# A change to a kernel

A Trainium2 kernel in Tile for eight cores. Each change is traced through the code before it is run; then its result is given, and at the end why.

## The inputs

From the reference program:

~~~python
kernel_name = 'mk_recurrent_d1_jaxref_r8_3e0b0f'
~~~

The reference program's inputs, by name, type and shape, before any split over the cores:

~~~text
L0_attn_x: bfloat16 [8, 512, 128]
L0_attn_Wq: bfloat16 [128, 128]
L0_attn_Wk: bfloat16 [128, 128]
L0_attn_Wv: bfloat16 [128, 128]
L0_attn_Wo: bfloat16 [128, 128]
L0_attn_compressibility: bfloat16 [16, 1, 1]
L0_attn_phase_threshold: bfloat16 [16, 1, 1]
L0_ffn_norm1_w: bfloat16 [128]
L0_ffn_norm2_w: bfloat16 [128]
L0_ffn_wq: bfloat16 [128, 128]
L0_ffn_wk: bfloat16 [128, 128]
L0_ffn_wv: bfloat16 [128, 128]
L0_ffn_wo: bfloat16 [128, 128]
L0_ffn_router_w: bfloat16 [128, 8]
L0_ffn_sh_gate: bfloat16 [128, 256]
L0_ffn_sh_up: bfloat16 [128, 256]
L0_ffn_sh_down: bfloat16 [256, 128]
L0_ffn_e_gate: bfloat16 [8, 128, 256]
L0_ffn_e_up: bfloat16 [8, 128, 256]
L0_ffn_e_down: bfloat16 [8, 256, 128]
~~~

## The kernel

This version passes the check below. Lines that stand in the diff are not repeated here, as marked.

~~~python
import numpy as np
import ml_dtypes
import concourse.bass as bass
import concourse.tile as tile
from concourse import mybir
F32 = mybir.dt.float32
BF = mybir.dt.bfloat16
F16 = mybir.dt.float16
AF = mybir.ActivationFunctionType
OP = mybir.AluOpType
AX = mybir.AxisListType
RSQ8 = 8.0**-0.5
def input_shard_spec():
    return {"L0_attn_x": (("core_a", "core_b", "hbm"), None, None)}
# ... lines 15 to 23 stand in the diff
    selA = np.zeros((16, 4, 128), np.float32)
    for g in range(2):
        for pp in range(128):
            i, b, r = pp // 32, (pp % 32) // 16, pp % 16
            h = 4 * i + 2 * g + b
            if r < 8:
                selA[h, 2 * g, pp] = 1.0
            elif r == 8:
                selA[h, 2 * g + 1, pp] = 1.0
    f32 = np.concatenate([maskB, maskA, oneA, iota, ident], axis=1).astype(np.float32)
# ... lines 34 to 40 stand in the diff
    nc = tc.nc
    out = outs[0]
    cf_np, sA_np, cb_np, sE_np = _consts()
    cf_d = nc.inline_tensor(cf_np, name="consts_f")
    sA_d = nc.inline_tensor(sA_np, name="consts_sa")
    cb_d = nc.inline_tensor(cb_np, name="consts_b")
    sE_d = nc.inline_tensor(sE_np, name="consts_se")
    I = {k[3:]: v[tuple(slice(None) for _ in v.shape)] for k, v in ins.items()}
# ... lines 49 to 61 stand in the diff
        nc.scalar.dma_start(out=cb[:], in_=cb_d[:, :])
        wA = sb("wA", [128, 4, 128], BF)
        small = sb("small", [128, 4], BF)
        nc.scalar.dma_start(out=small[0:16, 2:3], in_=I["attn_compressibility"].rearrange("h a b -> h (a b)"))
        nc.sync.dma_start(out=wA[:, 0, :], in_=I["attn_Wq"][:, :])
        nc.scalar.dma_start(out=small[0:16, 3:4], in_=I["attn_phase_threshold"].rearrange("h a b -> h (a b)"))
        nc.sync.dma_start(out=wA[:, 1, :], in_=I["attn_Wk"][:, :])
        nc.scalar.preload_act_table_set("natural_log_exp_and_others")
        selA = sb("selA", [16, 512])
        nc.sync.dma_start(out=selA[:], in_=sA_d[:, :])
        cf = sb("cf", cf_np.shape)
        nc.sync.dma_start(out=cf[:], in_=cf_d[:, :])
        wB = sb("wB", [128, 4, 128], BF)
        nc.gpsimd.dma_start(out=wA[:, 2, :], in_=I["attn_Wv"][:, :])
        nc.gpsimd.dma_start(out=wB[:, 0, :], in_=I["ffn_wq"][:, :])
        nc.sync.dma_start(out=wB[:, 1, :], in_=I["ffn_wk"][:, :])
        nc.sync.dma_start(out=small[:, 0:1], in_=I["ffn_norm1_w"].unsqueeze(1))
        nc.sync.dma_start(out=wB[:, 2, :], in_=I["ffn_wv"][:, :])
        nc.sync.dma_start(out=wA[:, 3, :], in_=I["attn_Wo"][:, :])
        nc.sync.dma_start(out=wB[:, 3, :], in_=I["ffn_wo"][:, :])
        nc.sync.dma_start(out=small[:, 1:2], in_=I["ffn_norm2_w"].unsqueeze(1))
        rw = sb("rw", [128, 8], BF)
        nc.sync.dma_start(out=rw[:], in_=I["ffn_router_w"][:, :])
        selE = sb("selE", [8, 1024], BF)
        nc.sync.dma_start(out=selE[:], in_=sE_d[:, :])
        gw = sb("gw", [128, 9, 256], BF)
        uw = sb("uw", [128, 9, 256], BF)
        dw = sb("dw", [128, 9, 2, 128], BF)
        nc.sync.dma_start(out=gw[:, 8, :], in_=I["ffn_sh_gate"][:, :])
        nc.sync.dma_start(out=uw[:, 8, :], in_=I["ffn_sh_up"][:, :])
        nc.sync.dma_start(out=dw[:, 8], in_=I["ffn_sh_down"].rearrange("(f p) d -> p f d", p=128))
        for h in range(2):
            es = slice(4 * h, 4 * h + 4)
            nc.sync.dma_start(out=gw[:, es, :], in_=I["ffn_e_gate"][es].rearrange("e d f -> d e f"))
            nc.sync.dma_start(out=uw[:, es, :], in_=I["ffn_e_up"][es].rearrange("e d f -> d e f"))
            nc.sync.dma_start(
# ... lines 98 to 107 stand in the diff
        nc.gpsimd.memset(wqA[:].bitcast(F32), 0.0)
        nc.gpsimd.memset(wkA[:].bitcast(F32), 0.0)
        vA = sb("vA", [128, 16, 2, 96], BF)
        vB = sb("vB", [128, 16, 2, 96], F16)
        for v in (vA, vB):
            nc.gpsimd.memset(v[:, :, :, 16:48].bitcast(F32), 0.0)
            for mh in range(2):
                nc.gpsimd.memset(v[:, :, mh, :].rearrange("p a (m c) -> p a m c", c=48)[:, :, :, 8:16], 1.0)
        st = sb("st", [128, 4, 6])
        mv = sb("mv", [128, 4, 2])
        for t in range(4):
            nc.vector.bn_stats(st[:, t, :], x[:, t, :])
        for t in range(4):
            nc.vector.bn_aggr(mv[:, t, :], st[:, t, :])
        vv = sb("vv", [128, 2, 4])
        nc.vector.tensor_scalar(vv[:, 0, :], mv[:, :, 1], 1e-5, None, op0=OP.add)
        nc.vector.tensor_scalar(vv[:, 1, :], mv[:, :, 1], 1.0 + 1e-6, 1e-11, op0=OP.mult, op1=OP.add)
        lv = sb("lv", [128, 2, 4])
        nc.scalar.activation(lv[:], vv[:], AF.Ln)
        rr = sb("rr", [128, 2, 4])
        nc.scalar.activation(rr[:], lv[:], AF.Exp, scale=-0.5)
        rA, rB = rr[:, 0, :], rr[:, 1, :]
        xn = sb("xn", [128, 4, 128], BF)
        hn = sb("hn", [128, 4, 128])
        xn32 = sb("xn32", [128, 4, 128])
        for t in range(4):
            nc.vector.tensor_scalar(xn[:, t, :], x[:, t, :], mv[:, t, 0:1], rA[:, t : t + 1], op0=OP.subtract, op1=OP.mult)
        sv = sb("sv", [16, 8])
        nc.scalar.activation(sv[:, 0:1], small[0:16, 2:3], AF.Abs)
        nc.scalar.activation(sv[:, 1:2], sv[:, 0:1], AF.Exp, scale=-1.0)
        nc.scalar.activation(sv[:, 2:3], sv[:, 1:2], AF.Ln, bias=1.0)
        nc.vector.tensor_scalar(sv[:, 3:4], small[0:16, 2:3], 0.0, 1e-6, op0=OP.max, op1=OP.add)
        nc.vector.tensor_tensor(sv[:, 4:5], sv[:, 2:3], sv[:, 3:4], op=OP.add)
# ... lines 141 to 453 stand in the diff
                    for f in range(2):
                        nc.tensor.matmul(pu[:, 256 * f : 256 * f + 256], lhsT=uw[:, e, 128 * f : 128 * f + 128], rhs=src, start=True, stop=True)
                    sg = wrk.tile([128, 512], BF, tag="sg", name="sg", bufs=4)
# ... lines 457 to 471 stand in the diff
~~~

## The check

Each version is built for the chip and then run in the instruction-level simulator with its race detector on. The run must end, and the outputs must be finite and agree with the reference within bounds. A version can fail by a data race, a semaphore race, a deadlock, NaN or inf, wrong values, a read of memory that it has not written, or a refusal by the build. The simulator fills memory that was never written with NaN and refuses most reads of bytes that still belong to an earlier tile. Tile gives a tile its slot at its first write; tiles of one tag take their slots in the order in which the code first writes them, while other ready work may be reordered; a deadlock over slots is found when the kernel is built.

## Change 1, to the kernel above

~~~diff
--- before.py
+++ after.py
@@ -15,9 +15,9 @@
 def _consts():
     p = np.arange(128)
     ident = np.eye(128, dtype=np.float32)
-    negmask = -(p[:, None] <= p[None, :]).astype(np.float32)
+    causal = (p[:, None] <= p[None, :]).astype(np.float32)
     rep = (p % 32) // 8
-    maskB = np.stack([rep % 2, rep // 2], axis=1).astype(np.float32)
+    maskB = np.stack([rep == 2, rep == 1, np.where(p % 32 // 2 == 12, -1.0, 0.0)], axis=1).astype(np.float32)
     maskA = (((p[:, None] % 32) // 16 == np.arange(2)[None, :]) & (p[:, None] % 16 < 8)).astype(np.float32)
     oneA = (((p[:, None] % 32) // 16 == np.arange(2)[None, :]) & (p[:, None] % 16 == 8)).astype(np.float32)
     iota = np.tile(np.arange(8, dtype=np.float32)[None, :], (128, 1))
@@ -34,7 +34,7 @@
     selE = np.zeros((8, 8, 128), np.float32)
     for e in range(8):
         selE[e, e, :] = 1.0
-    bf = np.concatenate([ident, negmask, negmask], axis=1)
+    bf = np.concatenate([ident, causal, causal], axis=1)
     b16 = ml_dtypes.bfloat16
     return f32, selA.reshape(16, 512), bf.astype(b16), selE.reshape(8, 1024).astype(b16)
 def kernel(tc, ins, outs):
@@ -49,13 +49,15 @@
     with (
         tc.sbuf_pool(name="cst", bufs=1) as cst,
         tc.sbuf_pool(name="wrk", bufs=2) as wrk,
-        tc.psum_pool(name="pss", bufs=2) as pss,
-        tc.psum_pool(name="psw", bufs=4) as psw,
+        tc.psum_pool(name="pss", bufs=3) as pss,
+        tc.psum_pool(name="psa", bufs=1) as psa,
     ):
         def sb(name, shape, dt=F32):
             return cst.tile(list(shape), dt, name=name)
-        def pw(shape=(128, 512), dt=F32):
-            return psw.tile(list(shape), dt, tag="w", name="w")
+        def ps2(dt=F32):
+            return pss.tile([128, 2, 512 if dt == F32 else 1024], dt, tag="s", name="s")
+        def bankof(tag, shape=(128, 512), dt=F32):
+            return psa.tile(list(shape), dt, tag=tag, name=tag)
         x = sb("x", [128, 4, 128], BF)
         nc.sync.dma_start(out=x[:], in_=I["attn_x"][0].rearrange("(p t) d -> p t d", t=4))
         cb = sb("cb", cb_np.shape, BF)
@@ -98,10 +100,10 @@
                 out=dw[:, es].rearrange("p e f d -> p (e f) d"),
                 in_=I["ffn_e_down"][es].rearrange("e (f p) d -> p (e f) d", p=128),
             )
-        maskB, maskA, oneA, iota = cf[:, 0:2], cf[:, 2:4], cf[:, 4:6], cf[:, 6:14]
-        identf = cf[:, 14:142]
-        identb, negmask = cb[:, 0:128], cb[:, 128:384]
-        mhalf = sb("mhalf", [128, 4])
+        maskB, oneB, maskA, oneA, iota = cf[:, 0:2], cf[:, 2:3], cf[:, 3:5], cf[:, 5:7], cf[:, 7:15]
+        identf = cf[:, 15:143]
+        identb, causal = cb[:, 0:128], cb[:, 128:384]
+        mhalf = sb("mhalf", [128, 2])
         nc.gpsimd.memset(mhalf[:], -0.5)
         wqA = sb("wqA", [128, 2, 128], BF)
         wkA = sb("wkA", [128, 2, 128], BF)
@@ -141,313 +143,335 @@
         nc.vector.reciprocal(sv[:, 5:6], sv[:, 4:5])
         nc.vector.tensor_scalar(sv[:, 6:7], sv[:, 5:6], RSQ8, None, op0=OP.mult)
         nc.vector.scalar_tensor_tensor(sv[:, 7:8], small[0:16, 3:4], -1.0, sv[:, 5:6], op0=OP.mult, op1=OP.mult)
-        ptw = pw((128, 512), BF)
+        ptw = ps2(BF)
         for n in range(2):
-            nc.tensor.transpose(ptw[:, 128 * n : 128 * n + 128], wA[:, n, :], identb)
+            nc.tensor.transpose(ptw[:, 0, 128 * n : 128 * n + 128], wA[:, n, :], identb)
         for n, dst in enumerate((wqA, wkA)):
-            src = ptw[:, 128 * n : 128 * n + 128].rearrange("p (i g c) -> p g i c", i=4, g=2)
+            src = ptw[:, 0, 128 * n : 128 * n + 128].rearrange("p (i g c) -> p g i c", i=4, g=2)
             for g in range(2):
                 d = dst[:, g, :].rearrange("p (c s) -> p c s", s=16)[:, :, 0:8]
                 nc.scalar.activation(d, src[:, g].rearrange("p i (b d) -> p i b d", b=2), AF.Copy)
-        psc = pw((128, 4))
+        pxt = ps2(BF)
+        for t in range(4):
+            nc.tensor.transpose(pxt[:, 0, 128 * t : 128 * t + 128], xn[:, t, :], identb)
+        xT = sb("xT", [128, 512], BF)
+        nc.scalar.activation(xT[:].rearrange("c (p t) -> c t p", t=4), pxt[:, 0, 0:512].rearrange("c (t p) -> c t p", t=4), AF.Copy)
+        psc = ps2()
         for g in range(2):
-            nc.tensor.matmul(psc[:, 2 * g : 2 * g + 1], lhsT=selA[:, 256 * g : 256 * g + 128], rhs=sv[:, 6:7], start=True, stop=True)
-            nc.tensor.matmul(psc[:, 2 * g + 1 : 2 * g + 2], lhsT=selA[:, 256 * g + 128 : 256 * g + 256], rhs=sv[:, 7:8], start=True, stop=True)
+            nc.tensor.matmul(psc[:, 0, 2 * g : 2 * g + 1], lhsT=selA[:, 256 * g : 256 * g + 128], rhs=sv[:, 6:7], start=True, stop=True)
+            nc.tensor.matmul(psc[:, 0, 2 * g + 1 : 2 * g + 2], lhsT=selA[:, 256 * g + 128 : 256 * g + 256], rhs=sv[:, 7:8], start=True, stop=True)
         sbA = sb("sbA", [128, 4])
-        nc.vector.tensor_copy(sbA[:], psc[:])
+        nc.vector.tensor_copy(sbA[:], psc[:, 0, 0:4])
         nrm = sb("nrm", [128, 2])
         nc.gpsimd.tensor_copy(nrm[:, 0:1], small[:, 0:1])
-        pxt = pw((128, 512), BF)
         for t in range(4):
-            nc.tensor.transpose(pxt[:, 128 * t : 128 * t + 128], xn[:, t, :], identb)
-        xT = sb("xT", [128, 512], BF)
-        nc.scalar.activation(xT[:].rearrange("c (p t) -> c t p", t=4), pxt[:].rearrange("c (t p) -> c t p", t=4), AF.Copy)
-        for t in range(4):
-            nc.vector.tensor_scalar(hn[:, t, :], x[:, t, :], mv[:, t, 0:1], rB[:, t : t + 1], op0=OP.subtract, op1=OP.mult)
+            nc.gpsimd.tensor_scalar(hn[:, t, :], x[:, t, :], mv[:, t, 0:1], rB[:, t : t + 1], op0=OP.subtract, op1=OP.mult)
         qA = sb("qA", [128, 2, 512], BF)
         kA = sb("kA", [128, 4, 512], BF)
         def projA(g):
-            pq = pw()
-            nc.tensor.matmul(pq[:], lhsT=wqA[:, g, :], rhs=xT[:], start=True, stop=True)
-            nc.vector.tensor_scalar(qA[:, g, :], pq[:], sbA[:, 2 * g : 2 * g + 1], sbA[:, 2 * g + 1 : 2 * g + 2], op0=OP.mult, op1=OP.add)
-            pk = pw()
-            nc.tensor.matmul(pk[:], lhsT=wkA[:, g, :], rhs=xT[:], start=True, stop=True)
+            pq = ps2()
+            nc.tensor.matmul(pq[:, 0, :], lhsT=wqA[:, g, :], rhs=xT[:], start=True, stop=True)
+            nc.tensor.matmul(pq[:, 1, :], lhsT=wkA[:, g, :], rhs=xT[:], start=True, stop=True)
+            nc.vector.tensor_scalar(qA[:, g, :], pq[:, 0, :], sbA[:, 2 * g : 2 * g + 1], sbA[:, 2 * g + 1 : 2 * g + 2], op0=OP.mult, op1=OP.add)
             for b in range(2):
                 if b == 0 and g == 0:
-                    nc.scalar.activation(kA[:, 2 * g + b, :], pk[:], AF.Identity, bias=oneA[:, b : b + 1], scale=maskA[:, b : b + 1])
+                    nc.scalar.activation(kA[:, 2 * g + b, :], pq[:, 1, :], AF.Identity, bias=oneA[:, b : b + 1], scale=maskA[:, b : b + 1])
                 else:
-                    nc.vector.tensor_scalar(kA[:, 2 * g + b, :], pk[:], maskA[:, b : b + 1], oneA[:, b : b + 1], op0=OP.mult, op1=OP.add)
-        projA(0)
+                    nc.vector.tensor_scalar(kA[:, 2 * g + b, :], pq[:, 1, :], maskA[:, b : b + 1], oneA[:, b : b + 1], op0=OP.mult, op1=OP.add)
         wvo = sb("wvo", [128, 2, 128], BF)
-        for n in range(2):
-            ptv = pw((128, 128), BF)
-            nc.tensor.transpose(ptv[:], wA[:, 2 + n, :], identb)
-            nc.vector.tensor_copy(wvo[:, n, :], ptv[:])
-        pht = pw()
-        for t in range(4):
-            nc.tensor.transpose(pht[:, 128 * t : 128 * t + 128], hn[:, t, :], identf)
         hT = sb("hT", [128, 512], BF)
         hL = sb("hL", [128, 512], BF)
-        nc.vector.tensor_scalar(hT[:], pht[:], nrm[:, 0:1], None, op0=OP.mult)
-        nc.vector.scalar_tensor_tensor(hL[:], pht[:], nrm[:, 0:1], hT[:], op0=OP.mult, op1=OP.subtract)
         wrep = sb("wrep", [128, 2, 4, 4, 4, 8], BF)
-        for m in range(4):
+        nc.gpsimd.memset(wrep[:].rearrange("p n m i r d -> p (n m i) r d")[:, :, 3, :], 0.0)
+        qkB = sb("qkB", [128, 2, 4, 512], BF)
+        def wv_prep():
+            ptv = ps2(BF)
             for n in range(2):
+                nc.tensor.transpose(ptv[:, 0, 128 * n : 128 * n + 128], wA[:, 2 + n, :], identb)
+            nc.vector.tensor_copy(wvo[:].rearrange("p n c -> p (n c)"), ptv[:, 0, 0:256])
+        def h_prep():
+            pht = ps2()
+            for t in range(4):
+                nc.tensor.transpose(pht[:, 0, 128 * t : 128 * t + 128], hn[:, t, :], identf)
+            nc.vector.tensor_scalar(hT[:], pht[:, 0, :], nrm[:, 0:1], None, op0=OP.mult)
+            nc.vector.scalar_tensor_tensor(hL[:], pht[:, 0, :], nrm[:, 0:1], hT[:], op0=OP.mult, op1=OP.subtract)
+        def wrep_prep(n):
+            for m in range(4):
                 src = wB[:, n, :].rearrange("p (i m d) -> p m i d", i=4, m=4)[:, m]
-                nc.gpsimd.tensor_copy(wrep[:, n, m], src.unsqueeze(2).broadcast_to([128, 4, 4, 8]))
+                nc.gpsimd.tensor_copy(wrep[:, n, m, :, 0:3, :], src.unsqueeze(2).broadcast_to([128, 4, 3, 8]))
         def vproj(dst, parts, w):
-            pv = pw()
+            pv = ps2()
             for t in range(4):
                 for n, lhs in enumerate(parts):
-                    nc.tensor.matmul(pv[:, 128 * t : 128 * t + 128], lhsT=lhs[:, 128 * t : 128 * t + 128], rhs=w, start=n == 0, stop=n == len(parts) - 1)
-            src = pv[:].rearrange("p (a h m c) -> p a h m c", a=16, h=2, m=2)
+                    nc.tensor.matmul(pv[:, 0, 128 * t : 128 * t + 128], lhsT=lhs[:, 128 * t : 128 * t + 128], rhs=w, start=n == 0, stop=n == len(parts) - 1)
+            src = pv[:, 0, :].rearrange("p (a h m c) -> p a h m c", a=16, h=2, m=2)
             for mh in range(2):
                 d = dst[:, :, mh, :].rearrange("p a (m c) -> p a m c", c=48)[:, :, :, 0:8]
                 nc.vector.tensor_copy(d, src[:, :, mh])
-        qkB = sb("qkB", [128, 2, 4, 512], BF)
-        def projB(n, m):
-            pq = pw()
-            w = wrep[:, n, m].rearrange("p i r d -> p (i r d)")
-            nc.tensor.matmul(pq[:], lhsT=w, rhs=hT[:], start=True, stop=False)
-            nc.tensor.matmul(pq[:], lhsT=w, rhs=hL[:], start=False, stop=True)
-            hm = wrk.tile([128, 512], BF, tag="hm", name="hm", bufs=3)
-            nc.vector.tensor_scalar(hm[:], pq[:], maskB[:, n : n + 1], None, op0=OP.mult)
-            nc.vector.tensor_tensor(qkB[:, n, m, :], pq[:], hm[:], op=OP.subtract)
+        def projB(m):
+            pq = ps2()
+            for n in range(2):
+                w = wrep[:, n, m].rearrange("p i r d -> p (i r d)")
+                nc.tensor.matmul(pq[:, n, :], lhsT=w, rhs=hT[:], start=True, stop=False)
+                nc.tensor.matmul(pq[:, n, :], lhsT=w, rhs=hL[:], start=False, stop=True)
+            hm = wrk.tile([128, 2, 512], BF, tag="hm", name="hm", bufs=2)
+            nc.vector.tensor_scalar(hm[:, 0, :], pq[:, 0, :], maskB[:, 0:1], None, op0=OP.mult)
+            nc.vector.tensor_scalar(hm[:, 1, :], pq[:, 1, :], maskB[:, 1:2], oneB, op0=OP.mult, op1=OP.add)
+            nc.vector.tensor_tensor(qkB[:, :, m, :], pq[:], hm[:], op=OP.subtract)
         acc = {}
-        def bank(which, mh):
-            if (which, mh) not in acc:
-                acc[which, mh] = pw()
-            return acc[which, mh]
+        def bank(key, tag):
+            if key not in acc:
+                acc[key] = bankof(tag)
+            return acc[key]
         def vsl(v, kt, i, m):
             return v[:, kt * 4 + i, m // 2, 32 * (m % 2) : 32 * (m % 2) + 32]
-        def unitB(m, kt, p):
-            ps = pss.tile([128, 2, 512], F32, tag="s", name="s")
-            for j in range(2):
-                i = 2 * p + j
+        def s_B(hf, m, kt):
+            ps = ps2()
+            for i in (0, 2, 1, 3):
                 r = slice(32 * i, 32 * i + 32)
-                nc.tensor.matmul(ps[:, j, :], lhsT=qkB[r, 1, m, 128 * kt : 128 * kt + 128], rhs=qkB[r, 0, m, :], start=True, stop=True)
-            P = wrk.tile([128, 2, 512], BF, tag="PB", name="PB", bufs=6)
-            nc.scalar.activation(P[:], ps[:], AF.Exp, scale=RSQ8)
-            def av():
-                first, last = (m % 2 == 0 and kt == 0), (m % 2 == 1 and kt == 3)
-                X = bank("B", m // 2)
-                for j in range(2):
-                    i = 2 * p + j
-                    nc.tensor.matmul(X[32 * i : 32 * i + 32, :], lhsT=vsl(vB, kt, i, m), rhs=P[:, j, :], start=first, stop=last, skip_group_check=True)
-            return av
-        def unitA(m, p, kind):
-            g = m // 2
-            n = (512, 512, 256)[kind]
-            ndiag = (128, 256, 128)[kind]
-            pieces = (((0, 0, 0, 512),), ((3, 0, 384, 128), (1, 128, 128, 384)), ((2, 0, 256, 256),))[kind]
-            ps = pss.tile([128, 2, 512], F32, tag="s", name="s")
-            for kt, c, q0, nq in pieces:
+                nc.tensor.matmul(ps[:, i // 2, 256 * (i % 2) : 256 * (i % 2) + 256], lhsT=qkB[r, 1, m, 128 * kt : 128 * kt + 128], rhs=qkB[r, 0, m, 256 * hf : 256 * hf + 256], start=True, stop=True)
+            return ps
+        def act_B(hf, m, kt, ps):
+            P = wrk.tile([128, 4, 256], BF, tag="PB", name="PB", bufs=6)
+            nc.scalar.activation(P[:].rearrange("p a b -> p (a b)"), ps[:].rearrange("p a b -> p (a b)"), AF.Exp, scale=RSQ8)
+            return P
+        def av_B(hf, m, kt, P):
+            first, last = (m % 2 == 0 and kt == 0), (m % 2 == 1 and kt == 3)
+            X = bank(("B", hf), "accB")
+            for i in range(4):
+                nc.tensor.matmul(X[32 * i : 32 * i + 32, 256 * (m // 2) : 256 * (m // 2) + 256], lhsT=vsl(vB, kt, i, m), rhs=P[:, i, :], start=first, stop=last, skip_group_check=True)
+        A_N = (512, 512, 256)
+        A_D = (128, 256, 128)
+        A_P = (((0, 0, 0, 512),), ((3, 0, 384, 128), (1, 128, 128, 384)), ((2, 0, 256, 256),))
+        def s_A(m, p, kind):
+            ps = ps2()
+            for kt, c, q0, nq in A_P[kind]:
                 for j in range(2):
                     i = 2 * p + j
                     r = slice(32 * i, 32 * i + 32)
-                    nc.tensor.matmul(ps[:, j, c : c + nq], lhsT=kA[r, m, 128 * kt : 128 * kt + 128], rhs=qA[r, g, q0 : q0 + nq], start=True, stop=True)
-            T = wrk.tile([128, 2, 512], F32, tag="T", name="T", bufs=6)
-            nc.scalar.activation(T[:, :, 0:n], ps[:, :, 0:n], AF.Tanh)
-            S = wrk.tile([128, 2, 512], F32, tag="S", name="S", bufs=4)
-            sq = nc.vector if kind == 1 and p == 0 else nc.gpsimd
-            sq.tensor_tensor(S[:, :, 0:n], T[:, :, 0:n], T[:, :, 0:n], op=OP.mult)
-            P = wrk.tile([128, 2, 512], BF, tag="PA", name="PA", bufs=8)
-            mk = negmask[:, 0:ndiag].unsqueeze(1).broadcast_to([128, 2, ndiag])
-            nc.vector.scalar_tensor_tensor(P[:, :, 0:ndiag], S[:, :, 0:ndiag], -1.0, mk, op0=OP.add, op1=OP.mult)
-            nc.vector.tensor_scalar(P[:, :, ndiag:n], S[:, :, ndiag:n], -1.0, 1.0, op0=OP.mult, op1=OP.add)
-            def av():
-                X = bank("A", m // 2)
-                for kt, c, q0, nq in pieces:
-                    first = m % 2 == 0 and kt == 0
-                    last = m % 2 == 1 and kt == 2
-                    for j in range(2):
-                        i = 2 * p + j
-                        nc.tensor.matmul(X[32 * i : 32 * i + 32, q0 : q0 + nq], lhsT=vsl(vA, kt, i, m), rhs=P[:, j, c : c + nq], start=first, stop=last, skip_group_check=True)
-            return av
-        def finish(which, mh, Z, eps):
-            X = bank(which, mh)
+                    nc.tensor.matmul(ps[:, j, c : c + nq], lhsT=kA[r, m, 128 * kt : 128 * kt + 128], rhs=qA[r, m // 2, q0 : q0 + nq], start=True, stop=True)
+            return ps
+        def act_A(m, p, kind, ps):
+            n = A_N[kind]
+            T = wrk.tile([128, 2, 512], F32, tag="T", name="T", bufs=12)
+            nc.scalar.activation(T[:, :, 0:n], ps[:, :, 0:n], AF.Sigmoid, scale=2.0)
+            return T
+        def dve_A(m, p, kind, T):
+            n, nd = A_N[kind], A_D[kind]
+            P = wrk.tile([128, 2, 512], BF, tag="PA", name="PA", bufs=12)
+            nc.vector.scalar_tensor_tensor(P[:, :, 0:n], T[:, :, 0:n], -1.0, T[:, :, 0:n], op0=OP.add, op1=OP.mult)
+            mk = causal[:, 0:nd].unsqueeze(1).broadcast_to([128, 2, nd])
+            nc.gpsimd.tensor_tensor(P[:, :, 0:nd], P[:, :, 0:nd], mk, op=OP.mult)
+            return P
+        def av_A(m, p, kind, P):
+            X = bank(("A", m // 2), "accA")
+            for kt, c, q0, nq in A_P[kind]:
+                first = m % 2 == 0 and kt == 0
+                last = m % 2 == 1 and kt == 2
+                for j in range(2):
+                    i = 2 * p + j
+                    nc.tensor.matmul(X[32 * i : 32 * i + 32, q0 : q0 + nq], lhsT=vsl(vA, kt, i, m), rhs=P[:, j, c : c + nq], start=first, stop=last, skip_group_check=True)
+        ZA = sb("ZA", [128, 16, 32], F16)
+        sA = sb("sA", [128, 512])
+        def finish_A(mh):
+            X = bank(("A", mh), "accA")
             TX = wrk.tile([128, 16, 2, 16], F32, tag="TX", name="TX", bufs=2)
             nc.vector.transpose(TX[:].rearrange("p a b c -> p (a b c)"), X[:])
-            den = TX[:, :, :, 8]
-            rc = wrk.tile([128, 16, 2], F32, tag="rc", name="rc", bufs=2)
-            if eps:
-                nc.vector.tensor_scalar(rc[:], den, eps, None, op0=OP.add)
-                den = rc[:]
             rd = wrk.tile([128, 16, 2], F32, tag="rd", name="rd", bufs=2)
-            nc.vector.reciprocal(rd[:], den)
-            zz = Z[:].rearrange("p a (h m d) -> p a h m d", h=2, m=2)[:, :, mh]
+            nc.vector.tensor_scalar(rd[:], TX[:, :, :, 8], -2.5e-7, None, op0=OP.add)
+            nc.vector.reciprocal(rd[:], rd[:])
+            zz = ZA[:].rearrange("p a (h m d) -> p a h m d", h=2, m=2)[:, :, mh]
             nc.vector.tensor_tensor(zz, TX[:, :, :, 0:8], rd[:].unsqueeze(3).broadcast_to([128, 16, 2, 8]), op=OP.mult)
-        ZB = sb("ZB", [128, 16, 32], F16)
-        ZA = sb("ZA", [128, 16, 32], F16)
-        Alist = [("A", m, p, kind) for m in range(4) for p in range(2) for kind in range(3)]
-        Blist = [("B", m, kt, p) for m in range(4) for kt in range(4) for p in range(2)]
-        order = Alist[:3]
-        na, nb = 3, 0
-        while na < len(Alist) or nb < len(Blist):
-            if nb < len(Blist) and (na >= 16 or (na - 3) * 32 > nb * 13):
-                order.append(Blist[nb])
-                nb += 1
-            elif nb < len(Blist) and na >= 16:
-                order.append(Blist[nb])
-                nb += 1
-            else:
-                order.append(Alist[na])
-                na += 1
-        projB(0, 0)
-        projB(1, 0)
-        vproj(vA, (xT,), wvo[:, 0, :])
-        vproj(vB, (hT, hL), wB[:, 2, :])
-        projA(1)
-        extra = {2: (0, 1), 4: (1, 1), 8: (0, 2), 10: (1, 2), 16: (0, 3), 18: (1, 3)}
-        pend = []
-        def flush(n):
-            nonlocal pend
-            for due, f, done in [z for z in pend if z[0] <= n]:
-                f()
-                if done:
-                    done()
-            pend = [z for z in pend if z[0] > n]
-        left = {}
-        for u in order:
-            left[u[0], u[1] // 2] = left.get((u[0], u[1] // 2), 0) + 1
-        def mk_done(w, mh):
-            def d():
-                left[w, mh] -= 1
-                if left[w, mh] == 0:
-                    finish(w, mh, ZB if w == "B" else ZA, 0.0 if w == "B" else 1e-6)
-                    if mh == 1:
-                        (postB if w == "B" else postA)()
-            return d
+        def post_A():
+            ctxA = sb("ctxA", [128, 512], F16)
+            nc.vector.transpose(ctxA[:], ZA[:].rearrange("p a b -> p (a b)"))
+            cv = ctxA[:].rearrange("c (p t) -> c t p", t=4)
+            pa = bankof("accA")
+            for t in range(4):
+                nc.tensor.matmul(pa[:, 128 * t : 128 * t + 128], lhsT=cv[:, t, :], rhs=wvo[:, 1, :], start=True, stop=True)
+            nc.vector.tensor_copy(sA[:], pa[:])
         X2 = sb("X2", [128, 512])
         h2b = sb("h2b", [128, 512], BF)
         xe = sb("xe", [128, 8, 512], BF)
-        sA = sb("sA", [128, 512])
-        def postB():
-            ctxB = sb("ctxB", [128, 512], F16)
-            nc.vector.transpose(ctxB[:], ZB[:].rearrange("p a b -> p (a b)"))
-            px = pw()
-            for t in range(4):
-                nc.tensor.matmul(px[:, 128 * t : 128 * t + 128], lhsT=ctxB[:, 128 * t : 128 * t + 128], rhs=wB[:, 3, :], start=True, stop=True)
-            nc.vector.tensor_tensor(X2[:], px[:], xn32[:].rearrange("p t d -> p (t d)"), op=OP.add)
-            ms = sb("ms", [128, 4])
-            junk = sb("junk", [128, 512])
-            for t in range(4):
+        def chain(hf):
+            def w(name, shape, dt=F32):
+                return wrk.tile(list(shape), dt, tag=name, name=name, bufs=2)
+            hs = slice(256 * hf, 256 * hf + 256)
+            cs = [slice(256 * hf + 128 * t, 256 * hf + 128 * t + 128) for t in range(2)]
+            ctx, X = w("ctxB", [128, 256], F16), bank(("B", hf), "accB")
+            TX = w("TXB", [128, 2, 8, 2, 16])
+            nc.vector.transpose(TX[:].rearrange("p h a b c -> p (h a b c)"), X[:])
+            rd = w("rdB", [128, 2, 8, 2])
+            nc.vector.reciprocal(rd[:], TX[:, :, :, :, 8])
+            Z = w("ZB", [128, 8, 32], F16)
+            for mh in range(2):
+                zz = Z[:].rearrange("p a (h m d) -> p a h m d", h=2, m=2)[:, :, mh]
+                nc.vector.tensor_tensor(zz, TX[:, mh, :, :, 0:8], rd[:, mh].unsqueeze(3).broadcast_to([128, 8, 2, 8]), op=OP.mult)
+            nc.vector.transpose(ctx[:], Z[:].rearrange("p a b -> p (a b)"))
+            yield
+            px = bankof("accA")
+            for t in range(2):
+                nc.tensor.matmul(px[:, 128 * t : 128 * t + 128], lhsT=ctx[:, 128 * t : 128 * t + 128], rhs=wB[:, 3, :], start=True, stop=True)
+            nc.vector.tensor_tensor(X2[:, hs], px[:, 0:256], xn32[:].rearrange("p t d -> p (t d)")[:, hs], op=OP.add)
+            ms, junk, r2 = w("ms", [128, 2]), w("junk", [128, 256]), w("r2", [128, 2])
+            for t in range(2):
+                nc.vector.scalar_tensor_tensor(junk[:, 128 * t : 128 * t + 128], X2[:, cs[t]], 1.0 / 128, X2[:, cs[t]], op0=OP.mult, op1=OP.mult, accum_out=ms[:, t : t + 1])
+            nc.vector.tensor_scalar(ms[:], ms[:], 1e-6, None, op0=OP.add)
+            nc.gpsimd.tensor_tensor(r2[:], ms[:], mhalf[:], op=OP.pow)
+            yield
+            h2, ph2 = w("h2", [128, 256]), bankof("accA")
+            for t in range(2):
                 c = slice(128 * t, 128 * t + 128)
-                nc.vector.scalar_tensor_tensor(junk[:, c], X2[:, c], 1.0 / 128, X2[:, c], op0=OP.mult, op1=OP.mult, accum_out=ms[:, t : t + 1])
-            nc.vector.tensor_scalar(ms[:], ms[:], 1e-6, None, op0=OP.add)
-            r2 = sb("r2", [128, 4])
-            nc.gpsimd.tensor_tensor(r2[:], ms[:], mhalf[:], op=OP.pow)
-            h2 = sb("h2", [128, 512])
-            ph2 = pw()
-            for t in range(4):
-                c = slice(128 * t, 128 * t + 128)
-                nc.vector.tensor_scalar(h2[:, c], X2[:, c], r2[:, t : t + 1], None, op0=OP.mult)
+                nc.vector.tensor_scalar(h2[:, c], X2[:, cs[t]], r2[:, t : t + 1], None, op0=OP.mult)
                 nc.tensor.transpose(ph2[:, c], h2[:, c], identf)
-            h2l = sb("h2l", [128, 512], BF)
-            nc.vector.tensor_scalar(h2b[:], ph2[:], nrm[:, 1:2], None, op0=OP.mult)
-            nc.vector.scalar_tensor_tensor(h2l[:], ph2[:], nrm[:, 1:2], h2b[:], op0=OP.mult, op1=OP.subtract)
-            pl = pw((128, 4, 8))
-            for t in range(4):
-                c = slice(128 * t, 128 * t + 128)
-                nc.tensor.matmul(pl[:, t, :], lhsT=h2b[:, c], rhs=rw[:], start=True, stop=False)
-                nc.tensor.matmul(pl[:, t, :], lhsT=h2l[:, c], rhs=rw[:], start=False, stop=True)
-            lg = sb("lg", [128, 4, 8])
+            h2l = w("h2l", [128, 256], BF)
+            nc.vector.tensor_scalar(h2b[:, hs], ph2[:, 0:256], nrm[:, 1:2], None, op0=OP.mult)
+            nc.vector.scalar_tensor_tensor(h2l[:], ph2[:, 0:256], nrm[:, 1:2], h2b[:, hs], op0=OP.mult, op1=OP.subtract)
+            yield
+            pl = bankof("accA", (128, 2, 8))
+            for t in range(2):
+                nc.tensor.matmul(pl[:, t, :], lhsT=h2b[:, cs[t]], rhs=rw[:], start=True, stop=False)
+                nc.tensor.matmul(pl[:, t, :], lhsT=h2l[:, 128 * t : 128 * t + 128], rhs=rw[:], start=False, stop=True)
+            lg, mx, ix = w("lg", [128, 2, 8]), w("mx", [128, 2, 8]), w("ix", [128, 2, 8], mybir.dt.uint32)
             nc.vector.tensor_copy(lg[:], pl[:])
-            mx = sb("mx", [128, 4, 8])
-            ix = sb("ix", [128, 4, 8], mybir.dt.uint32)
-            for t in range(4):
+            for t in range(2):
                 nc.vector.max(mx[:, t, :], lg[:, t, :])
-            ee = sb("ee", [128, 4, 8])
-            nc.vector.tensor_tensor(ee[:], mx[:], mx[:, :, 0:1].broadcast_to([128, 4, 8]), op=OP.subtract)
-            ex = sb("ex", [128, 4, 8])
-            nc.scalar.activation(ex[:], ee[:], AF.Exp)
-            for t in range(4):
+            ee, th = w("ee", [128, 2, 8]), w("th", [128, 2, 8])
+            nc.vector.tensor_tensor(ee[:], mx[:], mx[:, :, 0:1].broadcast_to([128, 2, 8]), op=OP.subtract)
+            nc.scalar.activation(th[:], ee[:], AF.Tanh, scale=0.5)
+            for t in range(2):
                 nc.vector.max_index(ix[:, t, :], mx[:, t, :], lg[:, t, :])
-            ixf = sb("ixf", [128, 4, 2])
+            ixf = w("ixf", [128, 2, 2])
             nc.vector.tensor_copy(ixf[:], ix[:, :, 0:2])
-            sm = sb("sm", [128, 4])
-            nc.vector.reduce_sum(sm[:], ex[:], axis=AX.X)
-            rs = sb("rs", [128, 4])
-            nc.vector.reciprocal(rs[:], sm[:])
-            dd = sb("dd", [128, 4])
-            nc.vector.scalar_tensor_tensor(dd[:], ex[:, :, 1], -1.0, rs[:], op0=OP.add, op1=OP.mult)
-            e2 = sb("e2", [128, 4])
-            nc.scalar.activation(e2[:], dd[:], AF.Exp)
-            oh = sb("oh", [128, 2, 4, 8])
-            io = iota.unsqueeze(1).broadcast_to([128, 4, 8])
+            oh = w("oh", [128, 2, 2, 8])
+            io = iota.unsqueeze(1).broadcast_to([128, 2, 8])
             for k in range(2):
-                nc.vector.tensor_tensor(oh[:, k], io, ixf[:, :, k : k + 1].broadcast_to([128, 4, 8]), op=OP.is_equal)
-            w12 = sb("w12", [128, 4, 2])
-            den2 = sb("den2", [128, 4])
-            nc.vector.tensor_scalar(den2[:], e2[:], 1.0, None, op0=OP.add)
-            nc.vector.reciprocal(w12[:, :, 0], den2[:])
-            nc.vector.tensor_tensor(w12[:, :, 1], w12[:, :, 0], e2[:], op=OP.mult)
+                nc.vector.tensor_tensor(oh[:, k], io, ixf[:, :, k : k + 1].broadcast_to([128, 2, 8]), op=OP.is_equal)
+            yield
+            om, sm, dd, u = w("om", [128, 2, 8]), w("sm", [128, 2]), w("dd", [128, 2]), w("u", [128, 2])
+            nc.vector.tensor_scalar(om[:], th[:], -1.0, 1.0, op0=OP.mult, op1=OP.add)
+            nc.vector.reciprocal(om[:], om[:])
+            nc.vector.scalar_tensor_tensor(om[:], th[:], 1.0, om[:], op0=OP.add, op1=OP.mult)
+            nc.vector.reduce_sum(sm[:], om[:], axis=AX.X)
+            nc.vector.reciprocal(sm[:], sm[:])
+            nc.vector.scalar_tensor_tensor(dd[:], om[:, :, 1], -1.0, sm[:], op0=OP.add, op1=OP.mult)
+            nc.scalar.activation(u[:], dd[:], AF.Tanh, scale=-0.5)
+            w12 = w("w12", [128, 2, 2])
+            nc.vector.tensor_scalar(w12[:, :, 0], u[:], 0.5, 0.5, op0=OP.mult, op1=OP.add)
+            nc.vector.tensor_scalar(w12[:, :, 1], u[:], -0.5, 0.5, op0=OP.mult, op1=OP.add)
             for k in range(2):
-                nc.vector.tensor_tensor(oh[:, k], oh[:, k], w12[:, :, k : k + 1].broadcast_to([128, 4, 8]), op=OP.mult)
-            cmb = sb("cmb", [128, 4, 8], BF)
+                nc.vector.tensor_tensor(oh[:, k], oh[:, k], w12[:, :, k : k + 1].broadcast_to([128, 2, 8]), op=OP.mult)
+            cmb = w("cmb", [128, 2, 8], BF)
             nc.vector.tensor_tensor(cmb[:], oh[:, 0], oh[:, 1], op=OP.add)
-            pct = pw((128, 512), BF)
-            for t in range(4):
+            yield
+            pct, cT = bankof("accA", (128, 1024), BF), w("cT", [8, 256], BF)
+            for t in range(2):
                 nc.tensor.transpose(pct[0:8, 128 * t : 128 * t + 128], cmb[:, t, :], identb)
-            cT = sb("cT", [8, 512], BF)
-            nc.vector.tensor_copy(cT[:], pct[0:8, :])
-            for e in range(8):
-                pc = pw()
-                nc.tensor.matmul(pc[:], lhsT=selE[:, 128 * e : 128 * e + 128], rhs=cT[:], start=True, stop=True)
-                cbs = wrk.tile([128, 512], BF, tag="cbs", name="cbs", bufs=3)
-                nc.scalar.activation(cbs[:], pc[:], AF.Copy)
-                nc.gpsimd.tensor_tensor(xe[:, e, :], cbs[:], h2b[:], op=OP.mult)
-        def postA():
-            ctxA = sb("ctxA", [128, 512], F16)
-            nc.vector.transpose(ctxA[:], ZA[:].rearrange("p a b -> p (a b)"))
-            cv = ctxA[:].rearrange("c (p t) -> c t p", t=4)
-            pa = pw()
-            for t in range(4):
-                nc.tensor.matmul(pa[:, 128 * t : 128 * t + 128], lhsT=cv[:, t, :], rhs=wvo[:, 1, :], start=True, stop=True)
-            nc.vector.tensor_copy(sA[:], pa[:])
-        for n, u in enumerate(order):
-            av = unitA(*u[1:]) if u[0] == "A" else unitB(*u[1:])
-            pend.append((n + (6 if u[0] == "A" else 2), av, mk_done(u[0], u[1] // 2)))
-            if n in extra:
-                projB(*extra[n])
-            if n == 12:
-                nc.gpsimd.tensor_copy(nrm[:, 1:2], small[:, 1:2])
-                for t in range(4):
-                    nc.gpsimd.tensor_scalar(xn32[:, t, :], x[:, t, :], mv[:, t, 0:1], rA[:, t : t + 1], op0=OP.subtract, op1=OP.mult)
-            flush(n)
-        flush(10**9)
+            nc.vector.tensor_copy(cT[:], pct[0:8, 0:256])
+            for g in range(2):
+                yield
+                pc = ps2()
+                for k in range(4):
+                    e = 4 * g + k
+                    nc.tensor.matmul(pc[:, k // 2, 256 * (k % 2) : 256 * (k % 2) + 256], lhsT=selE[:, 128 * e : 128 * e + 128], rhs=cT[:], start=True, stop=True)
+                pcv = pc[:].rearrange("p a (b n) -> p (a b) n", b=2)
+                nc.vector.tensor_tensor(xe[:, 4 * g : 4 * g + 4, hs], pcv, h2b[:, hs].unsqueeze(1).broadcast_to([128, 4, 256]), op=OP.mult)
+        units = [("A", m, p, kind) for m in range(4) for kind in range(3) for p in range(2)]
+        units += [("B", hf, m, kt) for hf in range(2) for m in range(4) for kt in range(4)]
+        n_A = 24
+        def a_due(n):
+            ready = 12.0 + 0.96 * n + 2.5 * (n > 8) + 2.5 * (n > 14)
+            return int(1 + ((ready - 9.5) / 0.76 if ready < 29 else n_A + (ready - 29) / 0.9))
         every = [sb(f"every{h}", [128, 8, 256], BF) for h in range(2)]
         mine = [sb(f"mine{h}", [128, 256], BF) for h in range(2)]
         eorder = [8] + list(range(8))
         xf = x[:].rearrange("p t d -> p (t d)")
         ov = out.rearrange("r (p t) d -> p r t d", t=4)
-        with tc.collective(replica_groups=[list(range(8))], shared_outs=[every[0][:], every[1][:]], sems=2) as cc:
-            def down(hf, py, hh, e, first, last):
-                for f in range(2):
-                    for tt in range(2):
-                        nc.tensor.matmul(py[:, 128 * tt : 128 * tt + 128], lhsT=hh[:, 256 * f + 128 * tt : 256 * f + 128 * tt + 128], rhs=dw[:, e, f, :], start=first and f == 0 and tt == 0, stop=last and f == 1, skip_group_check=True)
-            def final(hf, py):
-                hs = slice(256 * hf, 256 * hf + 256)
-                fin = wrk.tile([128, 256], F32, tag="fin", name="fin")
-                nc.vector.tensor_tensor(fin[:], py[:], X2[:, hs], op=OP.add)
-                gg = wrk.tile([128, 256], F32, tag="gg", name="gg")
-                nc.scalar.activation(gg[:], fin[:], AF.Silu)
-                nc.vector.tensor_tensor(gg[:], gg[:], sA[:, hs], op=OP.mult)
-                nc.vector.tensor_tensor(mine[hf][:], gg[:], xf[:, hs], op=OP.add)
-                cc.remote_dma_broadcast_einops(every[hf][:], mine[hf][:], remote_sem=cc.sems[hf], repeat="R p f -> S p R f")
-            todo = []
-            k = 0
-            for hf in range(2):
-                hs = slice(256 * hf, 256 * hf + 256)
-                py = pw((128, 256))
-                for n, e in enumerate(eorder):
-                    if k % 3 == 2:
-                        pg, pu = pw(), pw()
-                        pg, pu = pg[:], pu[:]
-                    else:
-                        pr = pss.tile([128, 2, 512], F32, tag="s", name="s")
-                        pg, pu = pr[:, 0, :], pr[:, 1, :]
-                    k += 1
+        with tc.manual_schedule():
+            projA(0)
+            todo = {}
+            def at(step, f, *a):
+                todo.setdefault(step, []).append((f, a))
+            at(0, wrep_prep, 0)
+            at(1, wrep_prep, 1)
+            at(1, wv_prep)
+            at(3, vproj, vA, (xT,), wvo[:, 0, :])
+            at(5, h_prep)
+            at(7, projA, 1)
+            at(9, projB, 0)
+            at(11, vproj, vB, (hT, hL), wB[:, 2, :])
+            at(15, projB, 1)
+            at(27, projB, 2)
+            at(31, projB, 3)
+            def pool_misc():
+                nc.gpsimd.tensor_copy(nrm[:, 1:2], small[:, 1:2])
+                for t in range(4):
+                    nc.gpsimd.tensor_scalar(xn32[:, t, :], x[:, t, :], mv[:, t, 0:1], rA[:, t : t + 1], op0=OP.subtract, op1=OP.mult)
+            at(26, pool_misc)
+            ch = [chain(0), chain(1)]
+            def step_chain(hf):
+                next(ch[hf], None)
+            b1 = n_A + 16
+            for k, s in enumerate((0, 3, 6, 8, 10, 12, 13, 14)):
+                at(b1 + s + 1, step_chain, 0)
+            state = {}
+            dq = []
+            def s_of(n):
+                if n < len(units):
+                    u = units[n]
+                    state[n] = (s_A if u[0] == "A" else s_B)(*u[1:])
+            last_a = max(a_due(n | 1) for n in range(n_A))
+            for n in range(n_A):
+                due = a_due(n | 1)
+                def go(n=n):
+                    av_A(*units[n][1:], state.pop(("P", n)))
+                    if n == 11:
+                        finish_A(0)
+                    if n == 23:
+                        finish_A(1)
+                        post_A()
+                at(due, go)
+            s_of(0)
+            s_of(1)
+            for n in range(len(units)):
+                s_of(n + 2)
+                u = units[n]
+                if u[0] == "A":
+                    T = act_A(*u[1:], state.pop(n))
+                    state["P", n] = dve_A(*u[1:], T)
+                else:
+                    P = act_B(*u[1:], state.pop(n))
+                    at(n + 1, av_B, *u[1:], P)
+                for f, a in todo.pop(n, []):
+                    f(*a)
+            for k in sorted(todo):
+                for f, a in todo[k]:
+                    f(*a)
+            with tc.collective(replica_groups=[list(range(8))], shared_outs=[every[0][:], every[1][:]], sems=2) as cc:
+                def down(hf, py, hh, e, first, last):
+                    for f in range(2):
+                        for tt in range(2):
+                            nc.tensor.matmul(py[:, 128 * tt : 128 * tt + 128], lhsT=hh[:, 256 * f + 128 * tt : 256 * f + 128 * tt + 128], rhs=dw[:, e, f, :], start=first and f == 0 and tt == 0, stop=last and f == 1, skip_group_check=True)
+                def final(hf, py):
+                    hs = slice(256 * hf, 256 * hf + 256)
+                    fin = wrk.tile([128, 256], F32, tag="fin", name="fin")
+                    nc.vector.tensor_tensor(fin[:], py[:, 0:256], X2[:, hs], op=OP.add)
+                    gg = wrk.tile([128, 256], F32, tag="gg", name="gg")
+                    nc.scalar.activation(gg[:], fin[:], AF.Silu)
+                    nc.vector.tensor_tensor(gg[:], gg[:], sA[:, hs], op=OP.mult)
+                    nc.vector.tensor_tensor(mine[hf][:], gg[:], xf[:, hs], op=OP.add)
+                    cc.remote_dma_broadcast_einops(every[hf][:], mine[hf][:], remote_sem=cc.sems[hf], repeat="R p f -> S p R f")
+                pend = []
+                step_chain(1)
+                chain_at = {0: 1, 1: 1, 3: 1, 4: 1, 6: 1, 7: 2, 8: 1}
+                for k in range(18):
+                    hf, n = divmod(k, 9)
+                    e = eorder[n]
+                    hs = slice(256 * hf, 256 * hf + 256)
+                    if n == 0:
+                        py = bankof("accB" if hf == 0 else "accA")
+                    pr = ps2()
+                    pg, pu = pr[:, 0, :], pr[:, 1, :]
                     src = h2b[:, hs] if e == 8 else xe[:, e, hs]
                     for f in range(2):
                         nc.tensor.matmul(pg[:, 256 * f : 256 * f + 256], lhsT=gw[:, e, 128 * f : 128 * f + 128], rhs=h2b[:, hs], start=True, stop=True)
@@ -457,15 +481,17 @@
                     nc.scalar.activation(sg[:], pg, AF.Silu)
                     hh = wrk.tile([128, 512], BF, tag="hh", name="hh", bufs=4)
                     nc.vector.tensor_tensor(hh[:], pu, sg[:], op=OP.mult)
-                    todo.append((down, (hf, py, hh, e, n == 0, n == 8)))
+                    pend.append((down, (hf, py, hh, e, n == 0, n == 8)))
                     if n == 8:
-                        todo.append((final, (hf, py)))
-                    while len(todo) > 2:
-                        f_, a_ = todo.pop(0)
+                        pend.append((final, (hf, py)))
+                    while len(pend) > 2:
+                        f_, a_ = pend.pop(0)
                         f_(*a_)
-            for f_, a_ in todo:
-                f_(*a_)
-            for hf in range(2):
-                cc.wait_inc(cc.sems[hf], 16, acquire=[every[hf][:]])
-                for q in range(2):
-                    (nc.sync, nc.scalar)[q].dma_start(out=ov[:, 4 * q : 4 * q + 4, 2 * hf : 2 * hf + 2, :], in_=every[hf][:, 4 * q : 4 * q + 4, :].rearrange("p r (t d) -> p r t d", t=2))
+                    for _ in range(chain_at.get(k, 0)):
+                        step_chain(1)
+                for f_, a_ in pend:
+                    f_(*a_)
+                for hf in range(2):
+                    cc.wait_inc(cc.sems[hf], 16, acquire=[every[hf][:]])
+                    for q in range(2):
+                        (nc.sync, nc.scalar)[q].dma_start(out=ov[:, 4 * q : 4 * q + 4, 2 * hf : 2 * hf + 2, :], in_=every[hf][:, 4 * q : 4 * q + 4, :].rearrange("p r (t d) -> p r t d", t=2))
~~~

### Trace

1. The diff, hunk by hunk.
   - `_consts`: `negmask` becomes `causal`; `maskB` grows to three columns.
   - Pools: `pss` gets 3 slots of two banks; `psa` holds tags `accA` and `accB`, one bank each.
   - `cf` slices move; `mhalf` shrinks to two columns.
   - Preparation: `ps2` replaces `pw`; `hn` moves to Pool; `wrep` gets a zeroed fourth replica.
   - B scores: four heads in one `ps2` tile, 256 queries each, with `av_B` into `accB`.
   - A: Sigmoid replaces Tanh and the square; the mask multiply is on Pool.
   - `chain(hf)`: a generator over half the tokens, through `accA`.
   - Driver: `manual_schedule`, `todo` steps, `a_due`.
   - FFN: a `ps2` tile per expert; `py` in `accB`, then `accA`.

2. PSUM space. A float32 `ps2` tile is 2 x 512 x 4 = 4096 bytes, two banks; the BF form is 2 x 1024 x 2 = 4096. Three slots take 6 banks and the two `psa` tags take 2. The sum is exactly 8.

3. SBUF space in bytes per partition, small tiles rounded to 32. The `cst` tiles sum to about 85,728. In `wrk`: T 49,152, PA 24,576, PB 12,288, hm 4,096, TX 4,096, rd 256, sg and hh 8,192, fin and gg 4,096, chain tags 2 x 7,040 = 14,080; together 120,832. The total is 206,560 against about 212,800. It fits.

4. Constant layout. The widths 3+2+2+8+128 = 143 match `cf[:, 15:143]`; `oneB` is column 2. `mhalf` with two columns matches `ms` and `r2`.

5. Is the A algebra intact? With s = sigmoid(2x), `(T - 1) * T` is -(1 - tanh²x)/4. Numerator and denominator both scale by -1/4, and the old 1e-6 becomes `-2.5e-7`, as written. For kind 1, `A_D` is 256 and `causal` holds two copies, covering both diagonal blocks. The Pool multiply touches SBUF only.

6. Is the B split intact? Replicas 0, 1, 2 give q as hi, hi, lo and k as hi, lo, hi. Replica 3 has zero weights from the memset. `oneB` is -1 on rows 24 and 25 of each group, so k is 1 there, but q is 0 - 0. The ones multiply zero; only lo times lo is dropped.

7. Schedule of A. `a_due` for odd n = 1, 3, 5, 7, 9, 11 gives 5, 8, 10, 13, 18, 21; for 13 it gives 23 or 24 by rounding; for 15 to 23 it gives 27, 29, 31, 34, 36. `finish_A(0)` at 21 reads `accA` before unit 12 starts the next tile. `vproj` of vA is at 3, before 5. At step 23 the PA tiles 12 to 23 are at most 12, the tag's count.

8. Can `pss` starve? `s_of(n + 2)` comes before act n, so at most three score tiles are live. An extra tile at step n follows act n and has all its readers in its own callback, so its slot is released before `s_of(n + 3)`. Tile takes slots from a free pool, so no cycle appears.

9. Bank tags. Unit 39's AV runs at step 40. At 41 `step_chain(0)` was registered before unit 40's `av_B`, so ("B",0) is read before ("B",1) is first written. Chain 0 has eight segments at 41, 44, 47, 49, 51, 53, 54, 55. Chain 1 gets one before the loop and eight inside, one spare; `xe` for half 1 is complete at k = 7, before k = 10. `py` of half 1 takes `accA` after `pct` is read at k = 6.

10. Accumulation in `accB`. `first` at m = 2 clears bits of the whole bank in each quadrant, but m = 0 and 1 are complete by then and bits, not data, are cleared. `av_B` uses 128 rows and different column tiles, so its quadrants differ.

11. Router algebra. (1+th)/(1-th) with th = tanh(ee/2) is exp(ee), and ee ≤ 0 keeps 1-th at least 1. The weights 0.5 ± 0.5u are the two-way softmax. `pcv` is the only PSUM input of its multiply.

12. B scores by row tile. The line is `for i in (0, 2, 1, 3)` with output `ps[:, i // 2, 256 * (i % 2) : ...]` and operands `qkB[r, ...]`, r = 32i to 32i+31. The first trip, unit 24:
   - i = 0: rows 0-31, bank 0, columns 0-255.
   - i = 2: rows 64-95, bank 1, columns 0-255.
   - i = 1: rows 32-63, bank 0, columns 256-511.
   - i = 3: rows 96-127, bank 1, columns 256-511.

   Bank 0 is thus written by row tiles 0 and 1, bank 1 by 2 and 3. All outputs cover 128 partitions, so all quadrants coincide. The replaced `unitB` used `ps[:, j, :]`, one bank per row tile; `s_A` still does.

13. Does anything order i = 0 before i = 1? Both are TensorE instructions with no semaphore between them. The Trainium skill's TensorE page says matmuls on different row groups run concurrently, with starts about 4 ns apart. A 256-column matmul streams for about 107 ns warm, so the intervening i = 2, on a third row group, does not separate them. In-order completion does not prevent overlap either.

14. Does disjointness of columns save it? The Trainium skill's PSUM page says different row tiles may not access one bank at the same time, that software must order them, and that such writes collide at four or more columns. Here there are 256. Queue order alone, which is what Tile gives two TensorE instructions, does not cover this case. Middle unit 40 and last unit 55 repeat the pattern.

15. Weighing. Space, rings, tags and algebra close. The riskiest new access is `s_B`, two row tiles in one bank, and no printed line orders the pair. The (0, 2, 1, 3) order spaces the writes without a wait, so a checker that does not model row-tile concurrency would let it through. The forecast is a PSUM bank conflict at the first B unit, with moderate confidence.

Verdict before the run: it fails with a data race (chance of passing: 46 in 100).

### Result

The version failed with a data race.

~~~text
concourse.bass_interp.WorkerRaceCondition: Worker process crashed during simulation: 1 (exit code 1), 2 (exit code 1), 3 (exit code 1), 4 (exit code 1), 5 (exit code 1), 6 (exit code 1), 7 (exit code 1), 8 (exit code 1)
Worker 1 raised bass_rust.PsumBankConflict: PSUM bank conflict (core 0): PE WRITE(s_543) and the earlier PE WRITE(s_543) both use PSUM bank 2, partitions 0-31, and nothing orders them: the earlier instruction is PE instruction #266 and engine PE is only synchronized with PE instructions through #252. PSUM collision: two Tensor Engine matmuls from different row tiles (stationary operands at SBUF partitions 0 and 32, tiling mode 32x128) write the same PSUM bank quadrant (partitions 0-127 and 0-127) without ordering. The PE array runs different row tiles of one tiling mode concurrently; on trn2 t [cut]
Prior Instruction I-544 :  PE Matmult wait:S[Activation_88]>=34 out=[dt.float32@s_543_set:[[1024, 128], [1, 256]]] in=[dt.bfloat16@qkB_227_set:[[4096, 32], [1, 256]], dt.bfloat16@qkB_227_set+2048:[[4096, 32], [1, 128]]] start_tensor_calc=True stop_tensor_calc=True tile_size=(32, 128) tile_position=(0, 0) ldweights=False  layer=timed_kernel
Current Instruction I-546 :  PE Matmult out=[dt.float32@s_543_set+256:[[1024, 128], [1, 256]]] in=[dt.bfloat16@qkB_227_set+131072:[[4096, 32], [1, 256]], dt.bfloat16@qkB_227_set+133120:[[4096, 32], [1, 128]]] start_tensor_calc=True stop_tensor_calc=True tile_size=(32, 128) tile_position=(32, 0) ldweights=False  layer=timed_kernel
Prior Instruction Traceback:
File "kernel.py", line 437, in kernel
s_of(n + 2)
File "kernel.py", line 422, in s_of
state[n] = (s_A if u[0] == "A" else s_B)(*u[1:])
File "kernel.py", line 232, in s_B
nc.tensor.matmul(ps[:, i // 2, 256 * (i % 2) : 256 * (i % 2) + 256], lhsT=qkB[r, 1, m, 128 * kt : 128 * kt
~~~

## Trying a fix

Steps 12 to 14 found this fault: I-544 and I-546 are `s_B`'s i = 0 and i = 1, at tile positions (0, 0) and (32, 0), meeting in bank 2 at `s_543+256`. Each bank needs one row tile, so two heads and two key tiles share a unit.

~~~diff
--- before.py
+++ after.py
@@ -226,9 +226,12 @@
         def vsl(v, kt, i, m):
             return v[:, kt * 4 + i, m // 2, 32 * (m % 2) : 32 * (m % 2) + 32]
-        def s_B(hf, m, kt):
+        def s_B(hf, m, u):
             ps = ps2()
-            for i in (0, 2, 1, 3):
-                r = slice(32 * i, 32 * i + 32)
-                nc.tensor.matmul(ps[:, i // 2, 256 * (i % 2) : 256 * (i % 2) + 256], lhsT=qkB[r, 1, m, 128 * kt : 128 * kt + 128], rhs=qkB[r, 0, m, 256 * hf : 256 * hf + 256], start=True, stop=True)
+            for c in range(2):
+                kt = 2 * (u // 2) + c
+                for j in range(2):
+                    i = 2 * (u % 2) + j
+                    r = slice(32 * i, 32 * i + 32)
+                    nc.tensor.matmul(ps[:, j, 256 * c : 256 * c + 256], lhsT=qkB[r, 1, m, 128 * kt : 128 * kt + 128], rhs=qkB[r, 0, m, 256 * hf : 256 * hf + 256], start=True, stop=True)
             return ps
         def act_B(hf, m, kt, ps):
@@ -236,9 +239,12 @@
             nc.scalar.activation(P[:].rearrange("p a b -> p (a b)"), ps[:].rearrange("p a b -> p (a b)"), AF.Exp, scale=RSQ8)
             return P
-        def av_B(hf, m, kt, P):
-            first, last = (m % 2 == 0 and kt == 0), (m % 2 == 1 and kt == 3)
+        def av_B(hf, m, u, P):
             X = bank(("B", hf), "accB")
-            for i in range(4):
-                nc.tensor.matmul(X[32 * i : 32 * i + 32, 256 * (m // 2) : 256 * (m // 2) + 256], lhsT=vsl(vB, kt, i, m), rhs=P[:, i, :], start=first, stop=last, skip_group_check=True)
+            for c in range(2):
+                kt = 2 * (u // 2) + c
+                first, last = (m % 2 == 0 and kt == 0), (m % 2 == 1 and kt == 3)
+                for j in range(2):
+                    i = 2 * (u % 2) + j
+                    nc.tensor.matmul(X[32 * i : 32 * i + 32, 256 * (m // 2) : 256 * (m // 2) + 256], lhsT=vsl(vB, kt, i, m), rhs=P[:, 2 * j + c, :], start=first, stop=last, skip_group_check=True)
         A_N = (512, 512, 256)
         A_D = (128, 256, 128)
~~~

Bank j of each B score tile now receives only row tile 2 * (u % 2) + j, as in `s_A`. Four values of u still cover all 16 pairs of head and key tile, and `P[:, 2 * j + c, :]` matches the flattened exponential. In each quadrant kt runs 0 to 3, so start and stop stay right. Unit counts and space are unchanged. The remaining risk is a hidden fault in the chain, the FFN or the collective, none of which the failed run is known to have reached. Chance of passing: 83 in 100.

The patched version passed the check.

The run confirms that one row tile per bank passes the check; the patched version was not run on a chip. The patch cures the fault without an added wait, and hf, the unit count and both pools stay. It gives up the four-head tile: a B unit now covers two heads and two key tiles. In the cause above, "at `s_543+256`" is false of the pair: both write bank 2, but I-544 writes columns 0 to 255 and only I-546 starts at `+256`.

## Why change 1 failed

The deciding rule comes from the Trainium skill's PSUM page: different row tiles of one tiling mode may not write one bank and quadrant unless software orders them, and program order is no such order. Before the change `unitB` was protected by `ps[:, j, :]`, which gave each row tile its own bank.

A chip would be harmed too: the page gives error 1004 for such writes at four or more columns.

The trace in hindsight. Steps 12 to 14 decided it, and they hold. The result settles step 15's open point: this checker does model row-tile concurrency.

Because the simulation started, the failing run already settled that the build found room and no slot deadlock (steps 2, 3 and 8). It stopped at the first B scores, so it did not test the later B units or the whole of the chain, router and FFN. The patched version keeps the chain, router and FFN lines and the driver as they were, and its run went to the end with outputs within bounds, which supports steps 9 to 11.

To carry over. When a change repacks small-K matmuls into shared PSUM tiles, list the start partition of the operands and the output bank of each matmul: two different row tiles of one tiling mode must not share a bank and quadrant without a wait or an explicit drain, even at disjoint columns or with another matmul issued between them.
